# A change to a kernel

A Trainium2 kernel in raw Bass. Each change is traced through the code before it is run; then its result is given, and at the end why.

## The inputs

From the reference program:

~~~python
kernel_name = 'mk_recurrent_d1_jaxref_r8_3ca12a'
~~~

The reference program's inputs, by name, type and shape:

~~~text
L0_attn_x: float32 [8, 512, 128]
L0_attn_ln1_w: float32 [128]
L0_attn_ln1_b: float32 [128]
L0_attn_in_proj_w: float32 [644, 128]
L0_attn_conv_w: float32 [384, 4]
L0_attn_conv_b: float32 [384]
L0_attn_dt_bias: float32 [4]
L0_attn_A_log: float32 [4]
L0_attn_D: float32 [4]
L0_attn_norm_w: float32 [256]
L0_attn_out_proj_w: float32 [128, 256]
L0_attn_ln2_w: float32 [128]
L0_attn_ln2_b: float32 [128]
L0_attn_mlp_w1: float32 [512, 128]
L0_attn_mlp_b1: float32 [512]
L0_attn_mlp_w2: float32 [128, 512]
L0_attn_mlp_b2: float32 [128]
L0_ffn_n1_w: float32 [128]
L0_ffn_n2_w: float32 [128]
L0_ffn_wq: float32 [128, 128]
L0_ffn_wk: float32 [128, 128]
L0_ffn_wv: float32 [128, 128]
L0_ffn_wo: float32 [128, 128]
L0_ffn_qn_w: float32 [8]
L0_ffn_kn_w: float32 [8]
L0_ffn_gate_w: float32 [4, 128]
L0_ffn_e0_up: float32 [256, 128]
L0_ffn_e0_down: float32 [128, 256]
L0_ffn_e1_w1: float32 [256, 128]
L0_ffn_e1_w2: float32 [256, 128]
L0_ffn_e1_down: float32 [128, 256]
L0_ffn_e2_l1: float32 [256, 128]
L0_ffn_e2_l2: float32 [256, 256]
L0_ffn_e2_l3: float32 [256, 256]
L0_ffn_e2_l4: float32 [128, 256]
L0_ffn_e3_down: float32 [128, 128]
L0_ffn_e3_up: float32 [256, 128]
L0_ffn_e3_out: float32 [128, 256]
~~~

## The kernel

This version passes the check below. Parts that the changes do not touch are left out, as marked.

~~~python
from contextlib import ExitStack
import concourse.bass as bass
from concourse import mybir
F32 = mybir.dt.float32
F32R = mybir.dt.float32r
BF16 = mybir.dt.bfloat16
ALU = mybir.AluOpType
ACT = mybir.ActivationFunctionType
AX = mybir.AxisListType
P = 128
B, L, D = 8, 512, 128
T = L // P
NH, HP, NS = 4, 64, 64
# ... lines 14 to 17 left out
G = 4
E = 4
MASKED = 32
OC = D - MASKED
# ... lines 22 to 25 left out
EXP_LN = "natural_log_exp_and_others"
UNITS = 8
# ... lines 28 to 42 left out
def build(nc, x, weights, vectors, rows, consts, out):
    with ExitStack() as ctx:
        def sb(name, shape, dt=F32):
            return ctx.enter_context(nc.sbuf_tensor("sb_" + name, shape, dt))
        def ps(name, shape, dt=F32):
            return ctx.enter_context(nc.psum_tensor(name, shape, dt))
        per, lead, made = {}, {}, []
        def signal(name, per_round, ahead=0):
            sem = ctx.enter_context(nc.semaphore(name))
            per[sem.name], lead[sem.name] = per_round, ahead
            made.append(sem)
            return sem
        def at(sem, r, k):
            return (r + 2 + lead[sem.name]) * per[sem.name] + k
# ... lines 57 to 62 left out
        after = cst[:, 2 * P:3 * P]
        ones = cst[:, 3 * P:4 * P]
        future = cst[:, 4 * P:5 * P]
        before = cst[:, 5 * P:5 * P + 16].rearrange("p (e f) -> p e f", e=E)
# ... lines 67 to 76 left out
        def w2(name, n):
            return w(name).rearrange("p (h n) -> p h n", n=n)
# ... lines 79 to 113 left out
        dec = sb("dec", [P, 3, T, NH])
# ... lines 115 to 135 left out
        x2 = sb("x2", [P, T, D])
# ... lines 137 to 143 left out
        wts = sb("wts", [P, T, E])
        share = pr[:].rearrange("p a h l -> p (a h) l")
        hm, h0, h2c = share[:, 0:4], share[:, 4:6], share[:, 6:8]
# ... lines 147 to 149 left out
        h1 = sb("h1", [P, 2, L])
        h3a = sb("h3a", [P, L])
        h3b = sb("h3b", [P, 2, L])
        gs = sb("gs", [P, T, D])
        S = [ps(f"S{i}", [P, 2, L]) for i in range(2)]
        R = [ps(f"R{i}", [P, L]) for i in range(4)]
# ... lines 156 to 188 left out
        cum_ps = signal("cum_ps", 1)
# ... lines 190 to 195 left out
        moe_ps = signal("moe_ps", T)
# ... lines 197 to 215 left out
        mT_sb = signal("mT_sb", G)
        act_up = signal("act_up", 17)
        conv_sb = signal("conv_sb", 1)
        zs_sb = signal("zs_sb", 1)
        dec_sb = signal("dec_sb", 1)
        seg_sb = signal("seg_sb", T)
        p_sb = signal("p_sb", G * UNITS)
# ... lines 223 to 227 left out
        gs_sb = signal("gs_sb", 1)
# ... lines 229 to 231 left out
        ao3_sb = signal("ao3_sb", 2)
        x1_sb = signal("x1_sb", T)
        ssqk_sb = signal("ssqk_sb", 1)
        ln2_sb = signal("ln2_sb", 2)
        x2_sb = signal("x2_sb", 2)
        nqk_sb = signal("nqk_sb", 4)
        lo_sb = signal("lo_sb", 1)
        xf_sb = signal("xf_sb", 1)
        x1n_sb = signal("x1n_sb", 1)
        gate_sb = signal("gate_sb", 6)
        wts_sb = signal("wts_sb", 13)
# ... lines 243 to 245 left out
        conv_dve = signal("conv_dve", 2 * TAPS)
        mx_sb = signal("mx_sb", G * UNITS)
        mhl_sb = signal("mhl_sb", 2 * G)
# ... lines 249 to 254 stand in the diff
        wm_sb = signal("wm_sb", T)
        yc_sb = signal("yc_sb", 2 * (T - 1))
        yz_sb = signal("yz_sb", T)
        h_sb = signal("h_sb", 1 + 2 * (T - 2))
# ... lines 259 to 262 left out
        x1b_sb = signal("x1b_sb", 1)
        conv_pool = signal("conv_pool", 2 * TAPS - 1)
        rs_sb = signal("rs_sb", T)
# ... lines 266 to 272 stand in the diff
            return u // 2, u % 2
        @block.sync
        def _(sp_e):
            for sem in (x_loaded, xres_loaded, c_moved, *m_moved, out_stored):
                sp_e.sem_inc(sem, per[sem.name])
            sp_e.dma_start(xin[:], x[0].rearrange("(t p) c -> p t c", p=P)).then_inc(x_loaded, 16)
            sp_e.dma_start(cst[:], consts).then_inc(c_loaded, 16)
            sp_e.dma_start(vec[:], vectors).then_inc(c_loaded, 16)
            sp_e.dma_start(row[:], rows).then_inc(c_loaded, 16)
            sp_e.dma_start(W[:, 0:W_HEAD], weights[:, 0:W_HEAD]).then_inc(wh_loaded, 16)
            sp_e.dma_start(W[:, W_HEAD:W_TOTAL], weights[:, W_HEAD:W_TOTAL]).then_inc(wt_loaded, 16)
            sp_e.sem_inc(xres_loaded, 16)
            sp_e.sem_inc(out_stored, 16)
            def move_maxima(r, g):
                sp_e.wait_ge(mT_sb, at(mT_sb, r, g + 1))
                for j in range(4):
                    sp_e.dma_start(qT[32 * j + 24:32 * j + 26, g, :].bitcast(F32),
                                   mT[2 * j:2 * j + 2, g % 2, :].bitcast(F32))\
                        .then_inc(m_moved[g], 16)
            def rnd(r, tail, head, nxt):
                if tail:
                    sp_e.wait_ge(out_stored, at(out_stored, r, 0))
                    sp_e.dma_start(xres[:], x[r].rearrange("(t p) c -> p t c", p=P))\
                        .then_inc(xres_loaded, 16)
                if head:
                    move_maxima(r, 0)
                    move_maxima(r, 1)
                    sp_e.wait_ge(conv_sb, at(conv_sb, r, 1))
                    sp_e.wait_ge(y_ps, at(y_ps, r, 0))
                    sp_e.dma_start(cT[:], xact[NS:2 * NS, 2, :]).then_inc(c_moved, 16)
                    sp_e.wait_ge(xn_sb, at(xn_sb, r, 1))
                    sp_e.wait_ge(xab_sb, at(xab_sb, r, 0))
                    sp_e.dma_start(xin[:], x[nxt].rearrange("(t p) c -> p t c", p=P))\
# ... lines 306 to 312 stand in the diff
                    move_maxima(r, 3)
            rnd(-1, False, True, 1)
            with sp_e.Fori(0, B - 2) as r:
                rnd(r, True, True, r + 2)
            rnd(B - 2, True, True, B - 1)
            rnd(B - 1, True, False, None)
            sp_e.wait_ge(out_stored, at(out_stored, B - 1, 16))
        @block.tensor
        def _(pe):
            def mm(o, lhsT, rhs, start=True, stop=True):
                return pe.matmul(o, lhsT, rhs, start=start, stop=stop, skip_group_check=True)
# ... lines 324 to 334 left out
            def max_scores(r, g, u):
                i, pair = unit(u)
                m = UNITS * g + u
                which = u % 2 if g < 2 else 0
                if m == 0 or m == 1:
                    pe.wait_ge(qT_sb, at(qT_sb, r, G))
# ... lines 341 to 350 stand in the diff
                    mm(S[which][:, h, 0:n], qT[j:j + 32, g, i * P:(i + 1) * P], kT[j:j + 32, g, 0:n],
                       True, False)
                for h in range(2):
                    o = mm(S[which][:, h, i * P:(i + 1) * P], identb[:], maskb[:], False, True)
                o.then_inc(s_ps, 1)
# ... lines 356 to 363 left out
            def exp_scores(r, g, u):
                i, pair = unit(u)
                e = UNITS * g + u
                which = 1 if g < 2 else u % 2
                if e == 0:
                    pe.wait_ge(mx_sb, at(mx_sb, r, 2 * UNITS))
                elif g < 2:
                    pe.wait_ge(p_sb, at(p_sb, r, e))
                elif e == 2 * UNITS:
                    pe.wait_ge(mx_sb, at(mx_sb, r, 4 * UNITS))
                elif e == 2 * UNITS + 1:
                    pe.wait_ge(p_sb, at(p_sb, r, e - 1))
                else:
                    pe.wait_ge(p_sb, at(p_sb, r, e - 1))
                if u == 0:
                    pe.wait_ge(m_moved[g], at(m_moved[g], r, 64))
                n = L - P * i
                for h in range(2):
                    j = 32 * (2 * pair + h)
                    o = mm(S[which][:, h, 0:n], kT[j:j + 32, g, i * P:(i + 1) * P],
                           qT[j:j + 32, g, i * P:L])
                o.then_inc(e_ps, 1)
            def weigh_values(r, g, u):
                i, pair = unit(u)
                e = UNITS * g + u
                pe.wait_ge(pm_sb, at(pm_sb, r, e + 1))
                pe.wait_ge(p_sb, at(p_sb, r, e + 1))
                if u == 0:
                    if g == 0:
                        pe.wait_ge(moe_sb, at(moe_sb, r, 3 * E))
# ... lines 394 to 396 left out
                for h in range(2):
                    j = 2 * pair + h
                    o = mm(R[0][32 * j:32 * j + 32, i * P:L], va[:, i, 4 * g + j, :],
                           pr[:, e % 4, h, 0:n], i == 0, i == T - 1)
                o.then_inc(pv_ps, 1)
            def turn_values(r, g):
                pe.wait_ge(oT_sb, at(oT_sb, r, g + 1))
                pe.wait_ge(yz_sb, at(yz_sb, r, g + 1))
                for t in range(T):
                    i = pe.transpose(R[3][:, t * P:(t + 1) * P], oT[:, g % 2, t * P:(t + 1) * P], ident)
# ... lines 407 to 422 stand in the diff
                    pe.wait_ge(h_sb, at(h_sb, r, 2 * c - 1))
                mm(R[1][:, :], after, rs[:, c % 2].rearrange("p h t -> p (h t)")).then_inc(seg_ps, 1)
            def scan_inputs(r, c):
                s = slice(c * P, (c + 1) * P)
                pe.wait_ge(conv_sb, at(conv_sb, r, 1))
                pe.wait_ge(c_moved, at(c_moved, r, 16))
                if c == 0:
                    pe.wait_ge(moe_sb, at(moe_sb, r, E))
                else:
                    pe.wait_ge(yT_sb, at(yT_sb, r, c))
                for n in range(3):
                    pe.transpose(R[2][:, n * P:(n + 1) * P], xact[:, n, s], ident)
                mm(R[2][:, 3 * P:4 * P], xact[0:NS, 2, s], cT[:, s]).then_inc(xt_ps, 1)
            def scan_outputs(r, c):
# ... lines 437 to 439 left out
                if c == 0:
                    pe.wait_ge(moe_sb, at(moe_sb, r, 2 * E))
                else:
                    pe.wait_ge(h_sb, at(h_sb, r, 2 * c - 1))
                    pe.wait_ge(ao_sb, at(ao_sb, r, 2 * c))
                    mm(R[3][:, DI:2 * DI], cT[:, s], hst[:], True, False)
                for n in range(2):
                    mm(R[3][:, n * P:(n + 1) * P], xact[:, n, s], diag_d[:, n, :], c == 0 and n == 0, False)
                for h in range(NH):
                    i = mm(R[3][:, h * HP:(h + 1) * HP], wm[:, c % 2, h, :],
                           xdt[:, c % 2, h * HP:(h + 1) * HP], False, True)
                i.then_inc(y_ps, 1)
            def new_state(r, c):
                pe.wait_ge(xw_sb, at(xw_sb, r, c + 1))
                pe.wait_ge(gm_sb, at(gm_sb, r, c + 1))
                pe.wait_ge(seg_sb, at(seg_sb, r, c + 1))
                if c >= 1:
                    pe.wait_ge(mT_sb, at(mT_sb, r, c + 2))
                mm(R[1][0:NS, 0:DI], btok[:, c % 2, :], xw[:, c % 2, :]).then_inc(hn_ps, 1)
# ... lines 459 to 464 left out
            def ring_free(r, k):
                if k == 0:
                    pe.wait_ge(xfT_sb, at(xfT_sb, r, 1))
                elif k == 1:
                    pe.wait_ge(x1T_sb, at(x1T_sb, r, 1))
                elif k == 2:
                    pe.wait_ge(gate_sb, at(gate_sb, r, 1))
                elif k == 3:
                    pe.wait_ge(x2_sb, at(x2_sb, r, 2))
                elif k - 4 <= 14:
                    pe.wait_ge(act_up, at(act_up, r, k - 3))
                elif k - 4 == 15:
                    pe.wait_ge(mT_sb, at(mT_sb, r, 1))
                elif k - 4 in (16, 17):
                    pe.wait_ge(act_up, at(act_up, r, k - 4))
                elif k - 4 in (18, 19):
                    pe.wait_ge(h1_sb, at(h1_sb, r, k - 21))
                elif k - 4 == 20:
                    pe.wait_ge(sv_sb, at(sv_sb, r, 1))
                else:
                    pe.wait_ge(mT_sb, at(mT_sb, r, 2))
            def up(r, k, name, n, src, ins=None):
                ring_free(r, k)
                if ins is not None:
                    pe.wait_ge(act_up, at(act_up, r, ins))
                if len(src) == 1:
                    lhs = [w(name)[:, n * P:(n + 1) * P]]
                else:
                    lhs = [w2(name, 256)[:, kk, n * P:(n + 1) * P] for kk in range(2)]
# ... lines 494 to 499 stand in the diff
            def project_z(r, n):
                t = (3, 0, 1, 2)[n]
# ... lines 502 to 505 left out
                mm(bank(t)[:, 0:DI + NH], xaT[:, t * P:(t + 1) * P], w("zdt")).then_inc(z_ps, 1)
            def stage_b(r, tail, head):
                if tail:
                    pe.wait_ge(yT_sb, at(yT_sb, r, 0))
                    for t in range(T):
                        for n in range(2):
                            i = mm(R[2][:, t * P:(t + 1) * P], yT[:, n, t * P:(t + 1) * P],
                                   w2("op", D)[:, n, :], n == 0, n == 1)
# ... lines 514 to 519 left out
                if head:
                    pe.wait_ge(xbT_sb, at(xbT_sb, r, 0))
                    pe.wait_ge(p_sb, at(p_sb, r, 0))
                    for t in range(T):
                        mm(bank(t)[:, 0:3 * D], xbT[:, t * P:(t + 1) * P], w("qkv")).then_inc(qkv_ps, 1)
                if tail:
                    pe.wait_ge(ao3_sb, at(ao3_sb, r, 2))
                    transposes(R[0], lambda t: ao[:, t, :]).then_inc(aoT_ps, 1)
                if head:
                    project_x(r, 0)
                if tail:
                    pe.wait_ge(aoT_sb, at(aoT_sb, r, 1))
                    for t in range(T):
                        i = mm(R[3][:, t * OC:(t + 1) * OC], aoT[:, t * P:(t + 1) * P], w("wo"))
                    i.then_inc(wo_ps, 1)
                if head:
# ... lines 536 to 539 left out
                if tail:
                    pe.wait_ge(x1n_sb, at(x1n_sb, r, 1))
                    pe.wait_ge(xbT_sb, at(xbT_sb, r, 0))
                    transposes(R[1], lambda t: x1n[:, t, :]).then_inc(x1T_ps, 1)
                    pe.wait_ge(xf_sb, at(xf_sb, r, 1))
# ... lines 545 to 548 left out
                if tail:
                    pe.wait_ge(xfT_sb, at(xfT_sb, r, 1))
                    pe.wait_ge(x1_sb, at(x1_sb, r, T))
# ... lines 552 to 610 left out
                if head:
                    ring_free(r, 15)
# ... lines 613 to 622 left out
                if tail:
                    if head:
                        ring_free(r, 19)
                    else:
                        pe.wait_ge(act_up, at(act_up, r, 12))
                    mm(R[19 % 4][:, :], w("e1b")[:, P:2 * P], xfT[:]).then_inc(up_ps, 1)
                m_unit(15)
                if tail:
                    ring_free(r, 20)
                    pe.wait_ge(act_up, at(act_up, r, 13))
                    for t in range(T):
                        for n in range(4):
                            i = mm(R[0][:, t * P:(t + 1) * P], hm[:, n, t * P:(t + 1) * P],
                                   w("w2")[:, n * D:(n + 1) * D], n == 0, n == 3)
                    i.then_inc(mlp_ps, 1)
# ... lines 638 to 670 stand in the diff
                            if g in (1, 2):
                                turn_maxima(r, g + 1, R[1])
                            if g >= 1:
                                turn_values(r, g - 1)
                        if u == 3:
                            scan_outputs(r, g)
                        if u == 4 and g < T - 1:
                            new_state(r, g)
                        if u == 7:
                            turn_y(r, g)
                        if g == 3 and u == 4:
                            prep_a(r)
                        if g == 3 and u == 6:
                            prep_b(r)
                weigh_values(r, G - 1, UNITS - 1)
            for sem in pe_sems:
                pe.sem_inc(sem, per[sem.name])
            for sem in (op_ps, ot3_ps, aoT_ps, wo_ps, xfT_ps, x1T_ps, gate_ps, up_ps, mlp_ps, moe_ps):
                pe.sem_inc(sem, per[sem.name])
# ... lines 690 to 698 left out
            stage_a(-1)
            pe.wait_ge(wt_loaded, 16)
            with pe.Fori(0, B - 1) as r:
                stage_b(r, True, True)
                stage_a(r)
            stage_b(B - 1, True, False)
        @block.scalar
        def _(act):
# ... lines 707 to 715 left out
            def evac_maxima(r, g, o):
# ... lines 717 to 721 left out
                act.activation(mT[:, g % 2, :], o[0:8, :], ACT.Copy).then_inc(mT_sb, 1)
            def evac_values(r, g):
                act.wait_ge(pv_ps, at(pv_ps, r, UNITS * (g + 1)))
# ... lines 725 to 729 left out
            def evac_y(r, c):
                act.wait_ge(yT_ps, at(yT_ps, r, c + 1))
                act.wait_ge(op_ps, at(op_ps, r, 1))
                for n in range(2):
                    i = act.activation(yT[:, n, c * P:(c + 1) * P], R[2][:, n * P:(n + 1) * P], ACT.Copy,
                                       scale=vec[:, V_NORM + n:V_NORM + n + 1])
                i.then_inc(yT_sb, 1)
            def evac_a(r):
                act.wait_ge(xaT_ps, at(xaT_ps, r, 1))
                act.wait_ge(z_ps, at(z_ps, r, T))
                act.activation(xaT[:], R[1][:, :], ACT.Identity, bias=vec[:, V_LN1B:V_LN1B + 1],
                               scale=vec[:, V_LN1W:V_LN1W + 1]).then_inc(xaT_sb, 1)
            def evac_b(r):
                act.wait_ge(xbT_ps, at(xbT_ps, r, 1))
                act.wait_ge(qkv_ps, at(qkv_ps, r, T))
                act.activation(xbT[:], R[1][:, :], ACT.Copy,
                               scale=vec[:, V_N1W:V_N1W + 1]).then_inc(xbT_sb, 1)
# ... lines 747 to 761 left out
            def stage_b(r, tail, head):
# ... lines 763 to 777 left out
                if tail:
# ... lines 779 to 788 left out
                    act.wait_ge(xf_sb, at(xf_sb, r, 0))
                    inverse_root(r, x2ss[:], r3, r3_sb, 1.0 / D, 1)
                if head:
# ... lines 792 to 797 left out
                    act.activation(rqk[:, 2], rqk[:, 1], ACT.Exp, scale=-0.5).then_inc(rqk_sb, 1)
# ... lines 799 to 802 left out
                if tail:
                    act.wait_ge(x1T_ps, at(x1T_ps, r, 1))
                    act.activation(x1T[:], R[1][:, :], ACT.Identity, bias=vec[:, V_LN2B:V_LN2B + 1],
                                   scale=vec[:, V_LN2W:V_LN2W + 1]).then_inc(x1T_sb, 1)
                    act.wait_ge(xfT_ps, at(xfT_ps, r, 1))
                    act.activation(xfT[:], R[0][:, :], ACT.Copy,
                                   scale=vec[:, V_N2W:V_N2W + 1]).then_inc(xfT_sb, 1)
                if head:
# ... lines 811 to 813 left out
                    act.activation(sp[:, 2], sp[:, 1], ACT.Exp, scale=-1.0).then_inc(spe_sb, 1)
                if tail:
                    act.wait_ge(gate_sb, at(gate_sb, r, 6))
                    act.wait_ge(wts_sb, at(wts_sb, r, 0))
                    act.activation(gt[:, 5], gt[:, 4], ACT.Exp).then_inc(gexp_sb, 1)
# ... lines 819 to 823 left out
                if tail:
                    act.wait_ge(moe_ps, at(moe_ps, r, 0))
# ... lines 826 to 829 left out
                    hidden(r, 1, h0[:, 1], ACT.Gelu)
# ... lines 831 to 835 left out
                    hidden(r, 7, h3b[:, 0], ACT.Gelu)
                    hidden(r, 8, h3b[:, 1], ACT.Gelu)
# ... lines 838 to 841 left out
                    hidden(r, 13, h2c[:, 0], ACT.Gelu)
                    hidden(r, 14, h2c[:, 1], ACT.Gelu)
                if head:
# ... lines 845 to 849 left out
                    act.activation(xact[:], cv[:], ACT.Silu).then_inc(conv_sb, 1)
                if tail:
                    act.wait_ge(h1_sb, at(h1_sb, r, 0))
                    act.wait_ge(y_ps, at(y_ps, r, 0))
                    hidden(r, 16, h1a[:, 0], ACT.Silu)
                    hidden(r, 17, h1a[:, 1], ACT.Silu)
                if head:
                    act.wait_ge(z_sb, at(z_sb, r, T))
                    act.wait_ge(spa_sb, at(spa_sb, r, 1))
                    act.activation(zs, zs, ACT.Silu).then_inc(zs_sb, 1)
                    evac_maxima(r, 1, R[1])
            def exponentiate(r, g, u):
                i, _ = unit(u)
                e = UNITS * g + u
                which = 1 if g < 2 else u % 2
                act.wait_ge(e_ps, at(e_ps, r, e + 1))
# ... lines 866 to 886 stand in the diff
                                           ACT.Exp).then_inc(seg_sb, 1)
                        if u == 2 and g in (1, 2):
                            evac_maxima(r, g + 1, R[1])
                        if u == 5:
                            act.wait_ge(yz_sb, at(yz_sb, r, g + 1))
                            act.wait_ge(ry_sb, at(ry_sb, r, 1))
                            act.wait_ge(yss_sb, at(yss_sb, r, g - 1))
# ... lines 894 to 903 stand in the diff
                evac_b(r)
                evac_values(r, G - 1)
            for sem in act_sems:
                act.sem_inc(sem, per[sem.name])
            for sem in (ry_sb, r2_sb, r3_sb, aoT_sb, x2ss_sb, xfT_sb, x1T_sb, gexp_sb, act_up, gs_sb):
                act.sem_inc(sem, per[sem.name])
            act.wait_ge(c_loaded, 48)
            act.wait_ge(pool_set, 3)
            act.preload_act_table_set(EXP_LN)
            act.activation(neg_a[:], row[:, R_ALOG:R_ALOG + NH], ACT.Exp).then_inc(act_set, 1)
            evac_a(-2)
            evac_b(-2)
            stage_b(-1, False, True)
            stage_a(-1, False)
            with act.Fori(0, B - 1) as r:
# ... lines 919 to 927 stand in the diff
            def vcol(n):
                return vec[:, n:n + 1]
            def values(r, g, turned, done):
# ... lines 931 to 933 left out
                dve.reciprocal(rden[:], view[:, :, :, HD]).then_inc(done, 1)
# ... lines 935 to 938 left out
            def maxima(r, g, u):
                i, pair = unit(u)
                which = u % 2 if g < 2 else 0
                dve.wait_ge(s_ps, at(s_ps, r, UNITS * g + u + 1))
                dve.tensor_reduce(mx[:, i, g, 2 * pair:2 * pair + 2], S[which][:, :, 0:P * (i + 1)],
                                  AX.X, ALU.max, negate=True).then_inc(mx_sb, 1)
            def split_maxima(r, g):
                dve.wait_ge(mx_sb, at(mx_sb, r, UNITS * (g + 1)))
# ... lines 947 to 951 left out
            def conv_taps(r, n, taps):
                for k in taps:
                    wk = vcol(V_CONVW + TAPS * n + k)
                    if k == TAPS - 1:
                        ts(cv[:, n], xc[:, n, k:k + L], wk, vcol(V_CONVB + n), ALU.mult,
                           ALU.add).then_inc(conv_dve, 1)
                    else:
                        dve.wait_ge(conv_dve, at(conv_dve, r, TAPS * n + 3 - k))
                        stt(out=cv[:, n], in0=xc[:, n, k:k + L], scalar=wk, in1=cv[:, n],
                            op0=ALU.mult, op1=ALU.add).then_inc(conv_dve, 1)
# ... lines 962 to 981 left out
            def gate_logits(r):
                flat = [gt[:, n].rearrange("p t e -> p (t e)") for n in range(12)]
                dve.wait_ge(gate_ps, at(gate_ps, r, 1))
                dve.tensor_copy(flat[0], R[2][:, 0:T * E]).then_inc(gate_sb, 1)
                dve.wait_ge(gate_sb, at(gate_sb, r, 1))
                tt(flat[1], flat[0], flat[0], ALU.is_equal).then_inc(gate_sb, 1)
                ts(flat[2], flat[0], FMAX, -FMAX, ALU.min, ALU.max).then_inc(gate_sb, 1)
                dve.wait_ge(gate_sb, at(gate_sb, r, 3))
                tt(flat[3], flat[2], flat[1], ALU.mult).then_inc(gate_sb, 1)
                dve.wait_ge(gate_sb, at(gate_sb, r, 4))
                dve.tensor_reduce(g1[:, 0, :], gt[:, 3], AX.X, ALU.max).then_inc(gate_sb, 1)
                dve.wait_ge(gate_sb, at(gate_sb, r, 5))
                tt(gt[:, 4], gt[:, 3], g1[:, 0, :].unsqueeze(2).broadcast_to([P, T, E]),
                   ALU.subtract).then_inc(gate_sb, 1)
            def gate_weights(r):
                prob = gt[:, 6]
                dve.wait_ge(gexp_sb, at(gexp_sb, r, 1))
                dve.tensor_reduce(g1[:, 1, :], gt[:, 5], AX.X, ALU.add).then_inc(wts_sb, 1)
                dve.wait_ge(wts_sb, at(wts_sb, r, 1))
                dve.reciprocal(g1[:, 2, :], g1[:, 1, :]).then_inc(wts_sb, 1)
                dve.wait_ge(wts_sb, at(wts_sb, r, 2))
                tt(prob, gt[:, 5], g1[:, 2, :].unsqueeze(2).broadcast_to([P, T, E]),
                   ALU.mult).then_inc(wts_sb, 1)
                dve.wait_ge(wts_sb, at(wts_sb, r, 3))
# ... lines 1006 to 1055 left out
            def stage_b(r, tail, head):
# ... lines 1057 to 1079 left out
                if head:
                    dve.wait_ge(sq_sb, at(sq_sb, r, 1))
                    dve.tensor_reduce(rqk[:, 0], sq[:].rearrange("p t a h d -> p (t a h) d"), AX.X,
                                      ALU.add).then_inc(ssqk_sb, 1)
                if tail:
# ... lines 1085 to 1089 left out
                    i.then_inc(x1n_sb, 1)
# ... lines 1091 to 1094 left out
                    i.then_inc(xf_sb, 1)
                if head:
# ... lines 1097 to 1102 left out
                    flat = sq[:].rearrange("p t a h d -> p t (a h d)")
                    tt(flat, flat, wqk[:].rearrange("p a h d -> p (a h d)").unsqueeze(1)
                       .broadcast_to([P, T, 2 * D]), ALU.mult).then_inc(nqk_sb, 1)
# ... lines 1106 to 1116 left out
                if head:
                    dve.wait_ge(z_sb, at(z_sb, r, T))
                    tt(sp[:, 0], zraw[:, :, DI:DI + NH],
                       row[:, R_DTB:R_DTB + NH].unsqueeze(1).broadcast_to([P, T, NH]),
                       ALU.add).then_inc(spa_sb, 1)
# ... lines 1122 to 1126 left out
                if head:
# ... lines 1128 to 1133 left out
                    for m in range(2 * UNITS):
                        maxima(r, m // UNITS, m % UNITS)
# ... lines 1136 to 1145 left out
                        if m == UNITS - 1:
                            split_maxima(r, 0)
                        if m == UNITS + 1 and tail:
                            gate_weights(r)
                        if m == 2 * UNITS - 1:
                            split_maxima(r, 1)
                elif tail:
                    gate_weights(r)
                if tail:
                    dve.wait_ge(moe_ps, at(moe_ps, r, 0))
                    for n in range(2):
                        dve.wait_ge(up_ps, at(up_ps, r, 18 + n))
                        dve.wait_ge(act_up, at(act_up, r, 16 + n))
                        tt(h1[:, n], R[(18 + n) % 4][:, :], h1a[:, n], ALU.mult).then_inc(h1_sb, 1)
                    dve.wait_ge(mlp_ps, at(mlp_ps, r, 1))
                    dve.wait_ge(x1b_sb, at(x1b_sb, r, 1))
                    tt(x1[:], R[0][:, :].rearrange("p (t c) -> p t c", t=T), x1[:],
                       ALU.add).then_inc(sv_sb, 1)
                    for t in range(T):
                        dve.wait_ge(moe_ps, at(moe_ps, r, t + 1))
                        for e in range(E):
                            if e:
                                dve.wait_ge(moe_sb, at(moe_sb, r, E * t + e))
                            else:
                                dve.wait_ge(wts_sb, at(wts_sb, r, 13))
                            stt(out=x2[:, t, MASKED:D], in0=R[(22 + t) % 4][:, e * OC:(e + 1) * OC],
# ... lines 1172 to 1177 stand in the diff
                dve.wait_ge(xw_sb, at(xw_sb, r, c - 1 if c >= 2 else 0))
                dve.wait_ge(hn_ps, at(hn_ps, r, c - 1 if c >= 2 else 0))
                tt(xdt[:, c % 2, :].rearrange("p (h d) -> p h d", h=NH),
# ... lines 1181 to 1190 left out
            def scan_combine(r, c):
# ... lines 1192 to 1197 left out
                else:
                    tt(yc[:, 0, :].rearrange("p (h d) -> p h d", h=NH),
                       R[3][:, DI:2 * DI].rearrange("p (h d) -> p h d", h=NH),
                       dec[:, 0, c, :].unsqueeze(2).broadcast_to([P, NH, HP]), ALU.mult)\
                        .then_inc(yc_sb, 1)
                    dve.wait_ge(yc_sb, at(yc_sb, r, 2 * c - 1))
                    tt(yc[:, 1, :], R[3][:, 0:DI], yc[:, 0, :], ALU.add).then_inc(yc_sb, 1)
                    dve.wait_ge(yc_sb, at(yc_sb, r, 2 * c))
                    y = yc[:, 1, :]
                tt(yz[:, c % 2, :], y, zraw[:, c, 0:DI], ALU.mult).then_inc(yz_sb, 1)
            def scan_state(r, c):
                dve.wait_ge(hn_ps, at(hn_ps, r, c + 1))
                if c == 0:
                    dve.tensor_copy(hst[:], R[1][0:NS, 0:DI]).then_inc(h_sb, 1)
                else:
                    tt(hdec[:].rearrange("p (h d) -> p h d", h=NH),
                       hst[:].rearrange("p (h d) -> p h d", h=NH),
                       dec[0:NS, 2, c, :].unsqueeze(2).broadcast_to([NS, NH, HP]),
# ... lines 1216 to 1222 stand in the diff
                           ALU.subtract, ALU.mult)
                i.then_inc(xn_sb, 1)
                for g in range(G):
# ... lines 1226 to 1235 stand in the diff
                            scan_combine(r, g)
                        if u == 5 and g < T - 1:
                            scan_state(r, g)
                        if u == 6 and g == 1:
                            stats(r)
                        if u == 5 and g == 2:
                            norms(r)
                    if g < 2:
# ... lines 1244 to 1250 stand in the diff
            dve.tensor_copy(identb[:], ident).then_inc(dve_set, 1)
            dve.tensor_copy(maskb[:], future).then_inc(dve_set, 1)
            for n, (col, scale) in enumerate(((R_QN, HD ** -0.5), (R_KN, 1.0))):
                ts(wqk[:, n], row[:, col:col + HD].unsqueeze(1).broadcast_to([P, AH, HD]), scale, None,
                   ALU.mult).then_inc(dve_set, 1)
            for n in range(2):
                ts(diag_d[:, n, :], ident, vcol(V_DCH + n), None, ALU.mult).then_inc(dve_set, 1)
            dve.wait_ge(act_set, 1)
            ts(neg_a[:], neg_a[:], -1.0, None, ALU.mult).then_inc(dve_set, 1)
# ... lines 1260 to 1270 stand in the diff
            def first_norms(r):
                var = mv[:, :, 1]
                pool.wait_ge(stat_sb, at(stat_sb, r, 2))
# ... lines 1274 to 1276 left out
                ts(lnv[:, 0, :], var, 1.0, EPS, ALU.mult, ALU.add).then_inc(rn_sb, 1)
# ... lines 1278 to 1285 left out
                ts(lnv[:, 4, :], lnv[:, 3, :], 1.0, EPS, ALU.mult, ALU.add).then_inc(rn_sb, 1)
                ts(lnv[:, 5, :], lnv[:, 3, :], 1.0, EPS_RMS, ALU.mult, ALU.add).then_inc(rn_sb, 1)
# ... lines 1288 to 1293 left out
            def stage_b(r, tail, head):
                if tail:
                    pool.wait_ge(x1n_sb, at(x1n_sb, r, 1))
                    tt(x1[:], x1[:], row[:, R_B2:R_B2 + D].unsqueeze(1).broadcast_to([P, T, D]),
                       ALU.add).then_inc(x1b_sb, 1)
                if head:
# ... lines 1300 to 1303 left out
                    ts(cv[:, n], xc[:, n, 3:3 + L], vec[:, V_CONVW + 4 * n + 3:V_CONVW + 4 * n + 4],
                       vec[:, V_CONVB + n:V_CONVB + n + 1], ALU.mult, ALU.add).then_inc(conv_pool, 1)
                    for i, k in enumerate((2, 1, 0)):
# ... lines 1307 to 1310 left out
                        ts(cm[:], xc[:, n, k:k + L], vec[:, tap:tap + 1], 0.0, ALU.mult,
                           ALU.add).then_inc(conv_pool, 1)
                        pool.wait_ge(conv_pool, at(conv_pool, r, 2 * i + 2))
                        tt(cv[:, n], cv[:, n], cm[:], ALU.add).then_inc(conv_pool, 1)
            def decays(r, c, tail):
                pool.wait_ge(dt_sb, at(dt_sb, r, 15))
                if c == 0 and tail:
                    pool.wait_ge(up_ps, at(up_ps, r, 11))
                pool.wait_ge(seg_ps, at(seg_ps, r, c - 1))
# ... lines 1320 to 1329 stand in the diff
                decays(r, 0, tail)
                for g in range(G):
                    for u in range(UNITS):
                        e = UNITS * g + u
                        pool.wait_ge(p_sb, at(p_sb, r, e + 1))
                        pool.sem_inc(pool_passed, 1)
                        keep = pr[:, e % 4, :, 0:P]
                        pool.affine_select(out=keep, in_=keep, compare_op=ALU.is_ge, fill=0.0, base=0,
                                           pattern=[[0, 2], [1, P]], channel_multiplier=-1)\
                            .then_inc(pm_sb, 1)
                        if u == 1 and g < T - 1:
                            pool.wait_ge(xdt_sb, at(xdt_sb, r, g + 1))
                            pool.wait_ge(dec_sb, at(dec_sb, r, 1))
                            pool.wait_ge(hn_ps, at(hn_ps, r, g - 1 if g >= 2 else 0))
                            tt(xw[:, g % 2, :].rearrange("p (h d) -> p h d", h=NH),
                               xdt[:, g % 2, :].rearrange("p (h d) -> p h d", h=NH),
                               dec[:, 1, g, :].unsqueeze(2).broadcast_to([P, NH, HP]),
# ... lines 1347 to 1353 stand in the diff
            for sem in pool_sems:
                pool.sem_inc(sem, per[sem.name])
            for sem in (x1b_sb, og_sb):
                pool.sem_inc(sem, per[sem.name])
# ... lines 1358 to 1369 left out
            stage_a(-1, False)
            with pool.Fori(0, B - 1) as r:
                stage_b(r, True, True)
                stage_a(r, True)
            stage_b(B - 1, True, False)
            join(B - 1)
def kernel(**inputs):
# ... lines 1377 to 1384 left out
    blocks = {
# ... lines 1386 to 1388 left out
        "wo": a["ffn_wo"].T[:, MASKED:],
# ... lines 1390 to 1415 left out
    at = np.arange(P)
# ... lines 1417 to 1429 left out
~~~

## The check

Each version is built for the chip and then run in the instruction-level simulator with its race detector on. The run must end, and the outputs must be finite and agree with the reference within bounds. A version can fail by a data race, a semaphore race, a deadlock, NaN or inf, wrong values, a read of memory that it has not written, or a refusal by the build. The simulator fills memory that was never written with NaN and refuses most reads of bytes that still belong to an earlier tile.

## Change 1, to the kernel above

~~~diff
--- before.py
+++ after.py
@@ -249,6 +249,7 @@
         h1_sb = signal("h1_sb", 2)
         sv_sb = signal("sv_sb", 1)
         moe_sb = signal("moe_sb", T * E)
+        gr_sb = signal("gr_sb", 1 + T)
         xn_sb = signal("xn_sb", 1)
         xdt_sb = signal("xdt_sb", T)
         gm_sb = signal("gm_sb", T)
@@ -266,7 +267,7 @@
         pm_sb = signal("pm_sb", G * UNITS)
         xw_sb = signal("xw_sb", T - 1)
         rn_sb = signal("rn_sb", 8, 1)
-        og_sb = signal("og_sb", 2)
+        og_sb = signal("og_sb", 3)
         pool_sems = made[:]
         block = ctx.enter_context(nc.Block())
         def unit(u):
@@ -306,7 +307,7 @@
                         .then_inc(x_loaded, 16)
                     move_maxima(r, 2)
                 if tail:
-                    sp_e.wait_ge(og_sb, at(og_sb, r, 2))
+                    sp_e.wait_ge(og_sb, at(og_sb, r, 3))
                     sp_e.dma_start(out[r].rearrange("(t p) c -> p t c", p=P), xres[:])\
                         .then_inc(out_stored, 16)
                 if head:
@@ -341,10 +342,10 @@
                     pe.wait_ge(kT_sb, at(kT_sb, r, G))
                 elif g < 2:
                     pe.wait_ge(mx_sb, at(mx_sb, r, m - 1))
-                elif m == 2 * UNITS:
-                    pe.wait_ge(mx_sb, at(mx_sb, r, m - 1))
                 else:
-                    pe.wait_ge(mx_sb, at(mx_sb, r, m))
+                    pe.wait_ge(mx_sb, at(mx_sb, r, m - 1 if m == 2 * UNITS else m))
+                    if m == 2 * UNITS:
+                        pe.wait_ge(dec_sb, at(dec_sb, r, 1))
                 n = P * (i + 1)
                 for h in range(2):
                     j = 32 * (2 * pair + h)
@@ -407,16 +408,15 @@
                 i.then_inc(ot_ps, 1)
             def cumulate(r):
                 pe.wait_ge(dt_sb, at(dt_sb, r, 15))
-                pe.wait_ge(moe_sb, at(moe_sb, r, 4 * E))
-                pe.wait_ge(mT_sb, at(mT_sb, r, 2))
+                pe.wait_ge(mx_sb, at(mx_sb, r, 2 * UNITS - 1))
                 flat = dta[:].rearrange("p c h -> p (c h)")
                 for n, lhs in enumerate((upto, after, ones)):
-                    i = mm(R[1][:, 16 * n:16 * n + 16], lhs, flat)
+                    i = mm(S[0][:, 0, 16 * n:16 * n + 16], lhs, flat)
                 i.then_inc(cum_ps, 1)
             def segments(r, c):
                 pe.wait_ge(rs_sb, at(rs_sb, r, c + 1))
                 if c == 0:
-                    pe.wait_ge(dec_sb, at(dec_sb, r, 1))
+                    pe.wait_ge(moe_sb, at(moe_sb, r, 4 * E))
                 elif c == 1:
                     pe.wait_ge(h_sb, at(h_sb, r, 1))
                 else:
@@ -494,6 +494,19 @@
                 for kk, (a, b) in enumerate(zip(lhs, src)):
                     i = mm(R[k % 4][:, :], a, b, kk == 0, kk == len(src) - 1)
                 i.then_inc(up_ps, 1)
+            def experts_down(r, t, head):
+                if t == 3 and not head:
+                    pe.wait_ge(act_up, at(act_up, r, 17))
+                else:
+                    ring_free(r, 22 + t)
+                if t == 0:
+                    pe.wait_ge(act_up, at(act_up, r, 17))
+                    pe.wait_ge(h1_sb, at(h1_sb, r, 2))
+                for e, (h, name) in enumerate(((h0, "e0d"), (h1, "e1d"), (h2c, "e2d"), (h3b, "e3d"))):
+                    for n in range(2):
+                        i = mm(R[(22 + t) % 4][:, e * OC:(e + 1) * OC], h[:, n, t * P:(t + 1) * P],
+                               w2(name, OC)[:, n, :], n == 0, n == 1)
+                i.then_inc(moe_ps, 1)
             def project_x(r, n):
                 pe.wait_ge(qkv_sb, at(qkv_sb, r, n + 1))
                 mm(bank(n), w("x")[:, n * P:(n + 1) * P], xaT[:]).then_inc(xbc_ps, 1)
@@ -638,33 +651,34 @@
                 if head:
                     ring_free(r, 21)
                     turn_maxima(r, 1, R[1])
-                if tail:
-                    for t in range(T):
-                        if t == 3 and not head:
-                            pe.wait_ge(act_up, at(act_up, r, 17))
-                        else:
-                            ring_free(r, 22 + t)
-                        if t == 0:
-                            pe.wait_ge(act_up, at(act_up, r, 17))
-                            pe.wait_ge(h1_sb, at(h1_sb, r, 2))
-                        for e, (h, name) in enumerate(((h0, "e0d"), (h1, "e1d"), (h2c, "e2d"), (h3b, "e3d"))):
-                            for n in range(2):
-                                i = mm(R[(22 + t) % 4][:, e * OC:(e + 1) * OC], h[:, n, t * P:(t + 1) * P],
-                                       w2(name, OC)[:, n, :], n == 0, n == 1)
-                        i.then_inc(moe_ps, 1)
+                    cumulate(r)
+                if tail:
+                    experts_down(r, 0, head)
+                if head:
+                    exp_scores(r, 0, 0)
+                    max_scores(r, 2, 0)
+                if tail:
+                    experts_down(r, 1, head)
+                if head:
+                    exp_scores(r, 0, 1)
+                    max_scores(r, 2, 1)
+                if tail:
+                    experts_down(r, 2, head)
+                    experts_down(r, 3, head)
             def stage_a(r):
-                exp_scores(r, 0, 0)
-                cumulate(r)
                 for g in range(G):
                     for u in range(UNITS):
                         e = UNITS * g + u
-                        if e > 0:
+                        if e == 0:
+                            scan_inputs(r, 0)
+                            segments(r, 0)
+                        if e > 1:
                             exp_scores(r, g, u)
-                        if g < 2:
-                            max_scores(r, g + 2, u)
+                            if g < 2:
+                                max_scores(r, g + 2, u)
                         if e > 0:
                             weigh_values(r, (e - 1) // UNITS, (e - 1) % UNITS)
-                        if u == 0:
+                        if u == 0 and g > 0:
                             segments(r, g)
                             scan_inputs(r, g)
                         if u == 2:
@@ -866,21 +880,26 @@
                 act.wait_ge(pv_ps, at(pv_ps, r, e - 3))
                 n = L - P * i
                 act.activation(pr[:, e % 4, :, 0:n], S[which][:, :, 0:n], ACT.Exp).then_inc(p_sb, 1)
+            def negative_exp(r):
+                act.wait_ge(moe_sb, at(moe_sb, r, T * E))
+                act.wait_ge(og_sb, at(og_sb, r, 0))
+                act.activation(gs[:], x2[:], ACT.Exp, scale=-1.0).then_inc(gs_sb, 1)
             def stage_a(r, tail):
+                act.preload_act_table_set(EXP_LN)
+                act.wait_ge(cum_ps, at(cum_ps, r, 1))
+                act.wait_ge(h_sb, at(h_sb, r, 0))
+                act.wait_ge(yc_sb, at(yc_sb, r, 0))
+                act.wait_ge(xw_sb, at(xw_sb, r, 0))
+                act.activation(dec[:].rearrange("p a c h -> p (a c h)"), S[0][:, 0, 0:48],
+                               ACT.Exp).then_inc(dec_sb, 1)
                 for g in range(G):
                     for u in range(UNITS):
                         exponentiate(r, g, u)
                         if u == 0:
-                            if g == 0:
-                                act.wait_ge(cum_ps, at(cum_ps, r, 1))
-                                act.wait_ge(h_sb, at(h_sb, r, 0))
-                                act.wait_ge(yc_sb, at(yc_sb, r, 0))
-                                act.wait_ge(xw_sb, at(xw_sb, r, 0))
-                                act.activation(dec[:].rearrange("p a c h -> p (a c h)"), R[1][:, 0:48],
-                                               ACT.Exp).then_inc(dec_sb, 1)
-                            else:
+                            if g > 0:
                                 evac_values(r, g - 1)
                                 evac_y(r, g - 1)
+                        if u == (1 if g == 0 else 0):
                             act.wait_ge(seg_ps, at(seg_ps, r, g + 1))
                             act.wait_ge(wm_sb, at(wm_sb, r, g - 1))
                             act.activation(es[:, g % 2].rearrange("p h t -> p (h t)"), R[1][:, :],
@@ -894,10 +913,8 @@
                             act.wait_ge(x2ss_sb, at(x2ss_sb, r, 1))
                             act.activation(junk[:, g % 2, :], yz[:, g % 2, :], ACT.Square,
                                            accum_out=yss[:, g:g + 1]).then_inc(yss_sb, 1)
-                        if u == 6 and g == 0 and tail:
-                            act.wait_ge(moe_sb, at(moe_sb, r, T * E))
-                            act.wait_ge(og_sb, at(og_sb, r, 0))
-                            act.activation(gs[:], x2[:], ACT.Silu).then_inc(gs_sb, 1)
+                        if u == 3 and g == 0 and tail:
+                            negative_exp(r)
                         if u == 5 and g == 3:
                             evac_a(r)
                 evac_y(r, T - 1)
@@ -919,9 +936,8 @@
                 stage_b(r, True, True)
                 stage_a(r, True)
             stage_b(B - 1, True, False)
-            act.wait_ge(moe_sb, at(moe_sb, B - 1, T * E))
-            act.wait_ge(og_sb, at(og_sb, B - 1, 0))
-            act.activation(gs[:], x2[:], ACT.Silu).then_inc(gs_sb, 1)
+            act.preload_act_table_set(EXP_LN)
+            negative_exp(B - 1)
         @block.vector
         def _(dve):
             tt, ts, stt = dve.tensor_tensor, dve.tensor_scalar, dve.scalar_tensor_tensor
@@ -1172,6 +1188,13 @@
                                 scalar=wts[:, t, e:e + 1],
                                 in1=x2[:, t, MASKED:D],
                                 op0=ALU.mult, op1=ALU.add).then_inc(moe_sb, 1)
+            def sigmoid(r, step):
+                if step == 0:
+                    dve.wait_ge(gs_sb, at(gs_sb, r, 1))
+                    ts(gs[:], gs[:], 1.0, None, ALU.add).then_inc(gr_sb, 1)
+                else:
+                    dve.wait_ge(gr_sb, at(gr_sb, r, 1))
+                    dve.reciprocal(gs[:, step - 1, :], gs[:, step - 1, :]).then_inc(gr_sb, 1)
             def scan_products(r, c):
                 dve.wait_ge(xt_ps, at(xt_ps, r, c + 1))
                 dve.wait_ge(y_ps, at(y_ps, r, c - 1))
@@ -1216,7 +1239,7 @@
                        ALU.mult).then_inc(h_sb, 1)
                     dve.wait_ge(h_sb, at(h_sb, r, 2 * c))
                     tt(hst[:], R[1][0:NS, 0:DI], hdec[:], ALU.add).then_inc(h_sb, 1)
-            def stage_a(r):
+            def stage_a(r, tail):
                 dve.wait_ge(rn_sb, at(rn_sb, r, 0))
                 for t in range(T):
                     i = ts(xn[:, t, :], xin[:, t, :], mv[:, t, 0:1], lnv[:, 1, t:t + 1],
@@ -1226,10 +1249,12 @@
                     for u in range(UNITS):
                         if g < 2:
                             maxima(r, g + 2, u)
-                        if u == 0:
+                        if u == (1 if g == 0 else 0):
                             scan_products(r, g)
-                        if u == 1:
+                        if u == (2 if g == 0 else 1):
                             scan_weights(r, g)
+                        if tail and (g, u) in ((0, 6), (0, 7), (1, 1), (1, 4), (1, 7)):
+                            sigmoid(r, ((0, 6), (0, 7), (1, 1), (1, 4), (1, 7)).index((g, u)))
                         if u == 2 and g >= 1:
                             values(r, g - 1, ot_ps, ao_sb)
                         if u == 4:
@@ -1244,7 +1269,7 @@
                         split_maxima(r, g + 2)
             for sem in dve_sems:
                 dve.sem_inc(sem, per[sem.name])
-            for sem in (ao3_sb, x1_sb, ln2_sb, x2_sb, xf_sb, x1n_sb, gate_sb, wts_sb, h1_sb, sv_sb, moe_sb):
+            for sem in (ao3_sb, x1_sb, ln2_sb, x2_sb, xf_sb, x1n_sb, gate_sb, wts_sb, h1_sb, sv_sb, moe_sb, gr_sb):
                 dve.sem_inc(sem, per[sem.name])
             stats(-2)
             dve.wait_ge(c_loaded, 48)
@@ -1260,11 +1285,13 @@
             norms(-2)
             dve.wait_ge(dve_set, 7)
             stage_b(-1, False, True)
-            stage_a(-1)
+            stage_a(-1, False)
             with dve.Fori(0, B - 1) as r:
                 stage_b(r, True, True)
-                stage_a(r)
+                stage_a(r, True)
             stage_b(B - 1, True, False)
+            for step in range(1 + T):
+                sigmoid(B - 1, step)
         @block.gpsimd
         def _(pool):
             tt, ts = pool.tensor_tensor, pool.tensor_scalar
@@ -1320,10 +1347,12 @@
                 tt(rs[:, c % 2], upto.unsqueeze(1).broadcast_to([P, NH, P]),
                    dta[:, c, :].unsqueeze(2).broadcast_to([P, NH, P]), ALU.mult).then_inc(rs_sb, 1)
             def join(r):
-                pool.wait_ge(gs_sb, at(gs_sb, r, 1))
+                pool.wait_ge(gr_sb, at(gr_sb, r, 1 + T))
+                tt(gs[:], x2[:], gs[:], ALU.mult).then_inc(og_sb, 1)
                 pool.wait_ge(sv_sb, at(sv_sb, r, 1))
+                pool.wait_ge(og_sb, at(og_sb, r, 1))
                 tt(gs[:], x1[:], gs[:], ALU.mult).then_inc(og_sb, 1)
-                pool.wait_ge(og_sb, at(og_sb, r, 1))
+                pool.wait_ge(og_sb, at(og_sb, r, 2))
                 pool.wait_ge(xres_loaded, at(xres_loaded, r, 16))
                 tt(xres[:], gs[:], xres[:], ALU.add).then_inc(og_sb, 1)
             def stage_a(r, tail):
@@ -1347,7 +1376,7 @@
                                ALU.mult).then_inc(xw_sb, 1)
                         if u == 4 and g < T - 1:
                             decays(r, g + 1, tail)
-                        if u == 0 and g == 1 and tail:
+                        if u == 0 and g == 2 and tail:
                             join(r)
                         if u == 1 and g == 2:
                             first_norms(r)
~~~

### Trace

1. Hunks, in order.
- `gr_sb` added, `1 + T` = 5 per round; `og_sb` goes from 2 to 3 per round; SP's output store waits for `og_sb` 3.
- `max_scores`: m = 16 waits `mx_sb` 15 and now `dec_sb` 1; m > 16 still waits `mx_sb` m.
- `cumulate`: waits `mx_sb` 15, drops `moe_sb` 16 and `mT_sb` 2, and writes `S[0][:, 0, 0:48]` instead of R[1].
- `segments(r, 0)` waits `moe_sb` 16 instead of `dec_sb` 1.
- `experts_down` is factored out. PE's stage_b tail becomes cumulate, down 0, exp(0,0), max(2,0), down 1, exp(0,1), max(2,1), down 2, down 3.
- PE's stage_a starts with scan_inputs and segments, and skips exp and max for e = 0 and 1.
- ACT: dec comes first in stage_a and reads S[0]; the es read moves to u = 1 for g = 0; Silu on x2 becomes Exp(-x2), plus table preloads.
- DVE: `sigmoid` steps added; scan_products and scan_weights move one unit later for g = 0.
- Pool: `join` gets a third product and moves to g = 2.

2. New semaphore accounting. `gr_sb` gets one increment from the add and T = 4 from the reciprocals: 5 = `1 + T`. It is primed by the extended `for sem in (... moe_sb, gr_sb)`. `og_sb` gets three from `join`, matching 3. Its priming uses `per[sem.name]`, so it follows. Counts agree.

3. `cumulate` on S[0]. Scores with g < 2 use `which = u % 2`, so m = 14 is the last user of S[0] and m = 15 uses S[1]. `mx_sb` 15 means that `maxima` for m = 14 has been read. The 48 fp32 columns take 192 bytes of the bank behind S[0]'s head 0. Each of the three matmuls has start=True; the groups are single matmuls in disjoint columns, so a cleared written-bit loses no sum. ACT reads all 48 after `cum_ps` 1. The overwrite by max(2,0) waits `dec_sb` 1. That closes the bank.

4. exp(0,0) on S[1]. `if e == 0: pe.wait_ge(mx_sb, at(mx_sb, r, 2 * UNITS))` requires 16, which includes the read of m = 15. DVE issues all sixteen maxima inside stage_b, in `for m in range(2 * UNITS): maxima(...)`, so this value arrives before the h1 products.

5. Can max(2,0), now inside PE's stage_b, wait for something behind it? It needs `dec_sb` 1, which ACT makes at the head of stage_a. ACT's stage_b needs `hidden` units 16 and 17 and `evac_maxima(r, 1, R[1])`, whose PE producers are issued earlier. The printed previous-round waits (`h_sb`, `yc_sb`, `xw_sb` at k = 0) are already met. It passes. `exponentiate(0,0)` follows and gives `p_sb` 1, which exp(0,1) needs; its printed `pv_ps` wait is at e - 3 = -3.

6. max(2,1), round r = -1 first. m = 2*8 + 1 = 17 and g = 2, so the branch is `pe.wait_ge(mx_sb, at(mx_sb, r, m - 1 if m == 2 * UNITS else m))`, that is, `mx_sb` 17 in this round. In absolute value this is (−1 + 2)*32 + 17 = 49. Priming gives 32 and stage_b's sixteen maxima give 48. The 49th is `maxima(r, 2, 0)`, from `if g < 2: maxima(r, g + 2, u)` at g = 0, u = 0 in DVE's stage_a. With tail False, DVE's stage_b has no moe wait, so DVE enters stage_a and posts 49 once max(2,0) has set `s_ps` 17. Round -1 gets through this point.

7. The same trip at r = 0, with tail and head True. The target is 2*32 + 17 = 81. DVE's stage_b brings the count to 64 + 16 = 80. It then runs the tail: h1[0], h1[1] (`h1_sb` 1, 2), the x1 sum (`sv_sb` 1), and `for t in range(T): dve.wait_ge(moe_ps, at(moe_ps, r, t + 1))`.

8. What does PE supply by then? experts_down 0 passes `ring_free(22)`: k - 4 = 18, `h1_sb` 1, plus `h1_sb` 2. `moe_ps` becomes 1. experts_down 1 passes `ring_free(23)`, `h1_sb` 2, and `moe_ps` becomes 2. PE then issues exp(0,1) and stops at max(2,1) until `mx_sb` is 81. experts_down 2 stands after it on the same PE queue.

9. DVE finishes t = 0 and t = 1 (eight `moe_sb` increments), then stops at `moe_ps` 3. That increment comes only from experts_down(r, 2), the sole code that increments `moe_ps` after the priming. Its old inline form was removed. The next `maxima`, the only source of `mx_sb` 81, is in `stage_a(r, tail)`, called after `stage_b(r, True, True)` in `with dve.Fori(0, B - 1)`.

10. Could the absolute target be met in another way? `mx_sb` has `per` 32 and zero `ahead`; the sem_inc priming happens once. The printed stage_b loop covers exactly m = 0 to 15, and `maxima` for m = 16 onwards is reached only from DVE's stage_a. The DVE queue is strict FIFO as the Trainium skill's page "TensorE: Matmul & The Clock Gate" states, so stage_a's reduction cannot pass the blocked moe instruction. The same page lets TensorE pull only weight loads ahead; matmuls keep program order, so experts_down 2 does not complete before max(2,1).

11. Old order for comparison: all four down projections were issued before any max of group 2, so DVE could leave stage_b first. In the new order down 2 and down 3 lie behind a wait for DVE's stage_a. The cycle is: PE max(2,1) waits for DVE maxima(2,0); that waits for DVE stage_b's t = 2; that waits for PE down 2; that waits for PE max(2,1).

12. Remaining places. `segments(r, 0)` waits `moe_sb` 16, covering R[1], read as expert t = 3 (25 % 4 = 1); at r = -1, with no expert output in R[1], its priming only meets that wait. `scan_inputs(r, 0)` uses R[2] under `moe_sb` E = 4, matching t = 0 in R[2].

13. Sigmoid data: Exp(-x2), add 1, reciprocal per t slice, then x2 times gs on Pool, all in SBUF and with waits between producer and reader. The sigmoid at g = 0, u = 6 needs `gs_sb` 1, given at ACT u = 3. An overflow of Exp would need x2 below about -88; the printed lines do not suggest it.

14. ACT reads dec from S[0] before `exponentiate(0,0)` reads S[1], which is a different bank. In the prologue the same order holds, and no ordering gap shows there.

15. Weighing. Races and value faults found: none in the printed lines. The wait cycle at r = 0 depends on no timing: every schedule brings PE to `mx_sb` 81 with 80 posted, and DVE to `moe_ps` 3 with 2 posted. The forecast is a hang in the first round that has both tail and head.

Verdict before the run: it deadlocks (chance of passing: 3 in 100).

### Result

The version deadlocked.

~~~text
DeadlockException: Deadlock detected!
simulate(): machine quiescent with 40 timeline(s) still parked — deadlock:
  core 0 I-1296: parked on SemWait { wait: SyncWait { sync_type: semaphore, id: 187, ant_name: Some("mx_sb"), wait_mode: sem_ge_reg, wait_value: None, wait_reg: Some("PE_tmp_1293") }, receive_overhead_ns: 29 }
  core 0 I-131: parked on SemWait { wait: SyncWait { sync_type: semaphore, id: 193, ant_name: Some("xn_sb"), wait_mode: sem_ge_reg, wait_value: None, wait_reg: Some("SP_tmp_125") }, receive_overhead_ns: 0 }
  core 0 I-2512: parked on SemWait { wait: SyncWait { sync_type: semaphore, id: 134, ant_name: Some("seg_ps"), wait_mode: sem_ge_reg, wait_value: None, wait_reg: Some("Activation_tmp_2280") }, receive_overhead_ns: 4 }
[cut]
~~~

## Trying a fix

Steps 6 to 11 found this fault: I-1296, parked on `mx_sb` through `PE_tmp_1293`, fits PE's max(2,1), with `experts_down(r, 2, head)` behind it. Both remaining down projections must precede that wait; deferring only `max_scores(r, 2, 1)` keeps the other overlap. The message is cut.

~~~diff
--- before.py
+++ after.py
@@ -662,8 +662,9 @@
                 if head:
                     exp_scores(r, 0, 1)
-                    max_scores(r, 2, 1)
                 if tail:
                     experts_down(r, 2, head)
                     experts_down(r, 3, head)
+                if head:
+                    max_scores(r, 2, 1)
             def stage_a(r):
                 for g in range(G):
~~~

PE can now post `moe_ps` 3 and 4 before it needs `mx_sb` 17, so DVE reaches its stage_a and posts it. `max_scores` calls keep their order and number, so `s_ps` still matches the maxima. `exp_scores(r, 0, 1)` writes S[1], and its output goes to `pr` slot 1, which the down projections do not read. The remaining risk is a race, hidden by the hang, among the moved `dec`, `x2` and `gs` accesses whose guards are partly left out. Chance of passing: 85 in 100.

The patched version passed the check.

The run confirms that PE and DVE no longer block each other, with the race detector quiet; it was not run on a chip. The patch cures the fault and gives up issuing max(2,1) before `experts_down` 2 and 3. "must precede that wait" holds only while `maxima(r, 2, 0)` stays in DVE's stage_a; making that call between the expert sums is another place to mend. The `dec`, `x2` and `gs` hunks were not tested alone.

## Why change 1 failed

The rule comes from the code: a wait cannot be met by an increment that stands behind it in the cycle. Before the change, PE issued all four down projections in stage_b ahead of every group 2 score, so DVE could leave stage_b and count on. A chip would hang too (not run): the Trainium skill keeps DVE strict FIFO and PE matmuls in program order.

The trace in hindsight. The forecast was right. Step 9, with the counts of step 7, decided it. One detail of step 1 is false and has no bearing on the verdict: `join` gains a second product, its third operation, not a third product. The result settles that an instruction waits on `mx_sb` through a PE register; the round and DVE's own wait are not shown in the printed part. Step 5 traced ACT partly over left-out lines, and ACT parked on `seg_ps` bears out that it got past `dec_sb` and `exponentiate(0,1)`. The pass of the patched version also leaves steps 3 and 12 to 14 without a simulator objection.

To carry over. When work is hoisted on one engine's queue between pieces that another engine consumes, check that the other engine posts each count awaited from it before it waits for a piece now placed behind that wait. Check every kind of round; here only a round where both branches run shows the cycle.
